# A change to a kernel

A Trainium2 kernel in raw Bass. Each change is traced through the code before it is run; then its result is given, and at the end why.

## The inputs

From the reference program:

~~~python
kernel_name = 'mk_rec_standalone_d1_rec_r8_39ba68'
~~~

The reference program's inputs, by name, type and shape:

~~~text
r_user_emb: float32 [2048, 16]
r_seq1_emb: float32 [2048, 200, 16]
r_target1_emb: float32 [2048, 16]
r_seq2_emb: float32 [2048, 200, 16]
r_target2_emb: float32 [2048, 16]
r_seq1_len: int32 [2048]
r_seq2_len: int32 [2048]
L0_rec_aW1: float32 [64, 16]
L0_rec_ab1: float32 [16]
L0_rec_aal1: float32 [16]
L0_rec_aW2: float32 [16, 8]
L0_rec_ab2: float32 [8]
L0_rec_aal2: float32 [8]
L0_rec_aW3: float32 [8, 1]
L0_rec_ab3: float32 [1]
L0_rec_mW1: float32 [80, 32]
L0_rec_mb1: float32 [32]
L0_rec_mal1: float32 [32]
L0_rec_mW2: float32 [32, 16]
L0_rec_mb2: float32 [16]
L0_rec_mal2: float32 [16]
L0_rec_mW3: float32 [16, 1]
L0_rec_mb3: float32 [1]
~~~

## The kernel

This version passes the check below. Parts that the changes do not touch are left out, as marked.

~~~python
from contextlib import ExitStack
import numpy as np
import concourse.bass as bass
from concourse import mybir
F32 = mybir.dt.float32
BF16 = mybir.dt.bfloat16
I32 = mybir.dt.int32
U16 = mybir.dt.uint16
ALU = mybir.AluOpType
ACT = mybir.ActivationFunctionType
AX_X = mybir.AxisListType.X
P = 128
B, L, D = 2048, 200, 16
AH1, AH2 = 16, 8
MH1, MH2 = 32, 16
TU = 64
NT = 2 * B // TU
NG, NU = 8, 8
COLS = NU * L
HC = COLS // 2
W2C = 2 * L
AJ = AH1 + AH2
PARTS = 3
NI, NA = 4, 2
NK = L // (NA * NI)
NC = 4
KC = -(-NK // NC)
K_OF = [0, KC, 2 * KC, NK - KC]
QJ = 8
TS = NA * KC * QJ
TW, TC, TM = 4, 8, 2
RX = 6
T_HEAD = [0, NT // 2 - 4, NT // 2]
HCOLS = [NU * t for t in T_HEAD]
C_G8 = 0
C_G16 = C_G8 + 8
C_G32 = C_G16 + 4
C_SEL = C_G32 + 4
C_M8 = C_SEL + 3
C_E16 = C_M8 + 64
C_ONE = C_E16 + P
C_IOTA = C_ONE + 256
C_END = C_IOTA + L
# ... lines 44 to 50 left out
K_END = K_B3 + 2
# ... lines 52 to 57 left out
    big = np.zeros((P, C_END), np.float32)
# ... lines 59 to 67 left out
    hot = np.zeros((P, 2, L), np.float32)
# ... lines 69 to 74 left out
def build(nc, tokens_t, tokens_r, targets, lens, heads, params, cbig, chot, y_out):
    bias1_dram = nc.dram_tensor("bias1_parts", (2, 2, PARTS, NT, 4 * 64), BF16).ap()
    bias2_dram = nc.dram_tensor("bias2_parts", (2, 2, PARTS, 2 * NT, 64), BF16).ap()
    mask_dram = nc.dram_tensor("mask_rows", (2, NG, NT, HC), BF16).ap()
    with ExitStack() as ctx:
        def sb(name, shape, dt=F32):
            return ctx.enter_context(nc.sbuf_tensor(name, shape, dt))
        def psum(name, shape):
            return ctx.enter_context(nc.psum_tensor(name, shape, F32))
        def sem(name):
            return ctx.enter_context(nc.semaphore(name))
        big = sb("big", [P, C_END])
        hot = sb("hot", [P, W2C], BF16)
        w16 = sb("w16", [P, N16])
        w2r = sb("w2r", [P, AH2 + 4])
# ... lines 90 to 97 left out
        tT = sb("tT", [P, NT * NU])
        UT = sb("UT", [P, 2, NT // 4, NU])
        Dall = sb("Dall", [P, 3, AJ])
# ... lines 101 to 104 left out
        BDc = sb("BDc", [P, NG * AJ])
# ... lines 106 to 110 left out
        beta1 = sb("beta1", [P, 1])
        W2b = sb("W2b", [P, AH2])
        BD2 = sb("BD2", [P, 32])
# ... lines 114 to 132 left out
        Mc = sb("Mc", [P, 2, 4, 2, 2 * L], BF16)
        pooled = sb("pooled", [P, NT * NU])
        X = sb("X", [P, RX, COLS])
        cb1 = sb("cb1", [P, 2, TC, 256], BF16)
        cb2 = sb("cb2", [P, 2, TC, P], BF16)
        Wt = sb("Wt", [P, 2, AJ * NU])
        Wc = sb("Wc", [P, 2, TW, AJ * NU])
        W = sb("W", [P, 2, TW, 3, 4, AH2 * NU])
        M2 = sb("M2", [P, 2, TM, HC], BF16)
        G1 = sb("G1", [P, 2, 2, HC])
        G2 = sb("G2", [P, 2, HC])
        H2 = sb("H2", [P, 2, HC])
        Hm = sb("Hm", [P, 2, HC])
# ... lines 146 to 152 left out
        x1 = psum("x1", [P, 2, 512])
        x2 = psum("x2", [P, 2, 512])
        sc = psum("sc", [P, 4, 512])
        big_in, hot_in, w16_in, k8_in, w32_in, mw1_in, b1_in, mb_in, lens_in, targets_in, users_in = (
            sem(n) for n in ("big_in", "hot_in", "w16_in", "k8_in", "w32_in", "mw1_in", "b1_in", "mb_in", "lens_in",
                             "targets_in", "users_in"))
        x_in = [sem(f"x_in{k}") for k in range(RX)]
        cb_in = [sem(f"cb_in{k}") for k in range(2)]
        w_in = [sem(f"w_in{k}") for k in range(2)]
        m_in = [sem(f"m_in{k}") for k in range(2)]
        bias_stored, mask_stored, y_stored = sem("bias_stored"), sem("mask_stored"), sem("y_stored")
        dve_chain, pool_chain = sem("dve_chain"), sem("pool_chain")
        dall_ready, t_done, ts_ready, small_done, dj_ready, bdc_ready, c_done = (
            sem(n) for n in ("dall_ready", "t_done", "ts_ready", "small_done", "dj_ready", "bdc_ready", "c_done"))
        w2_in = sem("w2_in")
        first_w = sem("first_w")
        wt_ready, head_scaled, lin2_done, mb_ready = (
            sem(n) for n in ("wt_ready", "head_scaled", "lin2_done", "mb_ready"))
        c2_evac, c3a_ready, c3b_ready, zeroed, bd2_ready, w3_ready, mask_ready, m_ready = (
            sem(n) for n in ("c2_evac", "c3a_ready", "c3b_ready", "zeroed", "bd2_ready", "w3_ready", "mask_ready",
                             "m_ready"))
        wc_ready, l1_done, silu1_done, x2_done, silu2_done, h2_done, hm_done, sc_done, ttr_done = (
            sem(n) for n in ("wc_ready", "l1_done", "silu1_done", "x2_done", "silu2_done", "h2_done", "hm_done",
                             "sc_done", "ttr_done"))
        hid1_done, hid2_done, hid3_done, hsilu1, hsilu2, hgate1, hgate2, ytanh, y_ready = (
            sem(n) for n in ("hid1_done", "hid2_done", "hid3_done", "hsilu1", "hsilu2", "hgate1", "hgate2", "ytanh",
                             "y_ready"))
        def loads_of_weights(group):
            return (group + 1) // 2 if group % 2 else group // 2
        hid1 = x1[:, :, 0:256]
        hid2 = x2[:, 0, 0:256]
        hid3 = x2[0:NG, 1, 0:256]
        block = ctx.enter_context(nc.Block())
        @block.sync
        def _(sp):
            def load_x(t):
                sp.dma_start(X[:, t % RX, :], tokens_t[t]).then_inc(x_in[t % RX], 16)
            def load_biases(group):
                k, ts = group % 2, slice(group * TC, group * TC + TC)
                for r in range(2):
                    sp.dma_start(cb1[64 * r:64 * r + 2 * PARTS, k], bias1_dram[:, r, :, ts]).then_inc(cb_in[k], 16)
                for b in range(2):
                    sp.dma_start(cb2[64 * b:64 * b + 2 * PARTS, k],
                                 bias2_dram[b, :, :, 2 * group * TC:2 * group * TC + 2 * TC]).then_inc(cb_in[k], 16)
            def spread_weights(group):
                k = group % 2
                sp.wait_ge(wc_ready, TW * group + TW)
                for g in range(NG):
                    sp.dma_start(W[16 * g:16 * g + 16, k, :, :, g % 4].rearrange("p t m n -> p (t m) n"),
                                 Wc[16 * g:16 * g + 16, k].rearrange("p t (m n) -> p (t m) n", m=3)
                                 ).then_inc(w_in[k], 16)
            def load_masks(group):
                k, t = group % 2, group * TM
                sp.dma_start(M2[:, k], mask_dram[:, :, t:t + TM].rearrange("c n t m -> (c n) (t m)").unsqueeze(1)
                             .to_broadcast([16, AH2, TM * HC])).then_inc(m_in[k], 16)
            def load_users(n):
                q, j = n // 2, n % 2
                for tp in range(2):
                    at = 64 * j + 16 * tp
                    sp.dma_start(UT[32 * q + 16 * j:32 * q + 16 * j + 16, tp],
                                 heads[at:at + 16, 0:512].rearrange("p (t c) -> p t c", c=32)[:, :, 8 * q:8 * q + 8]
                                 ).then_inc(users_in, 16)
# ... lines 215 to 228 left out
            sp.dma_start(w16[:],
                         params[0:16, 0:N16].unsqueeze(0).to_broadcast([8, 16, N16])).then_inc(w16_in, 16)
            sp.dma_start(tT[:], targets).then_inc(targets_in, 16)
            load_x(0)
            load_x(1)
            sp.wait_ge(c3a_ready, PARTS)
            for c in range(2):
                sp.dma_start(bias1_dram[c].rearrange("r n t m -> t (r n) m"),
                             C3a[c:P:2].rearrange("p r n m -> p (r n) m")).then_inc(bias_stored, 16)
            sp.wait_ge(c3b_ready, PARTS)
            sp.dma_start(bias2_dram.rearrange("b r n t m -> t (b r n) m"),
                         C3b[:].rearrange("p b r n m -> p (b r n) m")).then_inc(bias_stored, 16)
            sp.wait_ge(zeroed, 3)
            sp.wait_ge(bias_stored, 48)
            load_biases(0)
            load_x(2)
            sp.wait_ge(mask_ready, 4)
            for c in range(2):
                sp.dma_start(mask_dram[c].rearrange("n t m -> t n m")[0:TC],
                             Mc[c:2 * TC:2].rearrange("p a g b m -> p (a g) (b m)")).then_inc(mask_stored, 16)
            sp.wait_ge(mask_stored, 32)
            load_masks(0)
            for c in range(2):
                sp.dma_start(mask_dram[c].rearrange("n t m -> t n m")[TC:],
                             Mc[2 * TC + c:P:2].rearrange("p a g b m -> p (a g) (b m)")).then_inc(mask_stored, 16)
            load_masks(1)
            load_biases(1)
            for s in range(NT):
                if s % TC == 0 and s >= TC and s + TC < NT:
                    sp.wait_ge(x2_done, s)
                    load_biases(s // TC + 1)
                if s % TW == 0 and s + TW < NT:
                    if s >= TW:
                        sp.wait_ge(x2_done, s)
                    spread_weights(s // TW + 1)
                if s % TM == 0 and s >= 2 * TM and s < NT:
                    sp.wait_ge(sc_done, s - TM)
                    if s == TC:
                        sp.wait_ge(mask_stored, 64)
                    load_masks(s // TM)
                if s + 3 < NT:
                    if s + 3 >= RX:
                        sp.wait_ge(ttr_done, s + 4 - RX)
# ... lines 272 to 276 left out
            for n in range(2):
                lo, hi = T_HEAD[n] // 2, T_HEAD[n + 1] // 2
                sp.wait_ge(y_ready, n + 1)
                for z in range(2):
                    for j in range(2):
                        row = 2 * j + z
                        sp.dma_start(y_out[row:row + 1, 32 * lo:32 * hi].rearrange("o (t q u) -> (o q) t u", q=4, u=NU),
                                     yo[j:NG:2, z, lo:hi, :]).then_inc(y_stored, 16)
            sp.wait_ge(y_stored, 2 * 16 * 4)
        @block.scalar
        def _(act):
            act.dma_start(big[:], cbig).then_inc(big_in, 16)
            act.dma_start(b1r[:], params[0:1, K_B1:K_END].to_broadcast([P, AH1 + 2])).then_inc(b1_in, 16)
            act.dma_start(k8[:],
                          params[0:8, K_W8:K_W8 + 3].unsqueeze(0).to_broadcast([16, 8, 3])).then_inc(k8_in, 16)
            for b in range(2):
                for m in range(2):
                    at = 64 * b + 32 * m
                    act.dma_start(w2r[at:at + 32, :], params[AH2 * m:AH2 * m + AH2, R_W2:N16].unsqueeze(0)
                                  .to_broadcast([4, AH2, AH2 + 4])).then_inc(w2_in, 16)
            act.dma_start(hot[:].bitcast(U16), chot).then_inc(hot_in, 16)
            for c in range(2):
                act.dma_start(lens2[c:P:2],
                              lens.rearrange("(n v c i) (t g) -> n c i t v g", n=NC, c=2, i=NI, g=NG)[0, c, 0]
                              ).then_inc(lens_in, 16)
            act.wait_ge(big_in, 16)
            nc.scalar.activation(warm[:], big[:, 0:1], ACT.Silu)
            act.wait_ge(c_done, 1)
            for b in range(2):
                nc.scalar.activation(Cf2[:, b], x2[:, b, 0:P].rearrange("p (a r m) -> p r a m", a=2, r=2),
                                     ACT.Identity).then_inc(c2_evac, 1)
            for t in range(TW):
                act.wait_ge(wc_ready, t + 1)
                for g in range(4):
                    last = nc.scalar.activation(W[:, 0, t, :, g, :], Wc[:, 0, t].rearrange("p (m n) -> p m n", m=3),
                                                ACT.Identity, scale=big[:, C_G16 + g:C_G16 + g + 1])
                last.then_inc(first_w, 1)
            for s in range(NT + 1):
                for a in range(2):
                    if s < NT:
                        act.wait_ge(l1_done, 2 * s + a + 1)
                        if s >= 2:
                            act.wait_ge(x2_done, s - 1)
                        nc.scalar.activation(G1[:, s % 2, a].rearrange("p (n m) -> p n m", n=2), x1[:, :, 0:W2C],
                                             ACT.Silu).then_inc(silu1_done, 1)
                    if a == 0 and s >= 1:
                        t = s - 1
                        act.wait_ge(x2_done, t + 1)
                        if t >= 2:
                            act.wait_ge(h2_done, t - 1)
                        nc.scalar.activation(G2[:, t % 2].rearrange("p (n m) -> p n m", n=2), x2[:, :, 0:W2C],
                                             ACT.Silu).then_inc(silu2_done, 1)
            act.wait_ge(mb_in, 48)
            for r in range(2):
                nc.scalar.activation(mb_rows[64 * r:64 * r + 1, 0, :].rearrange("o (g h) -> o g h", h=MH1),
                                     mb_raw[64 * r:64 * r + 1, 0:MH1].unsqueeze(1).to_broadcast([1, 4, MH1]),
                                     ACT.Identity).then_inc(mb_ready, 1)
            nc.scalar.activation(mb_rows[0:1, 1, :].rearrange("o (g h) -> o g h", h=MH2),
                                 mb_raw[0:1, MH1:].unsqueeze(1).to_broadcast([1, 8, MH2]),
                                 ACT.Identity).then_inc(mb_ready, 1)
            for n in range(2):
                cols = slice(HCOLS[n], HCOLS[n + 1])
                act.wait_ge(hid1_done, n + 1)
                nc.scalar.activation(g1[:, :, cols], hid1[:, :, cols], ACT.Silu).then_inc(hsilu1, 1)
                act.wait_ge(hid2_done, n + 1)
                nc.scalar.activation(g2[:, cols], hid2[:, cols], ACT.Silu).then_inc(hsilu2, 1)
                act.wait_ge(hid3_done, n + 1)
                nc.scalar.activation(yt[:, cols], hid3[:, cols], ACT.Tanh, bias=mb3h[0:NG, 0:1],
                                     scale=0.5).then_inc(ytanh, 1)
        @block.vector
        def _(dve):
            count = [0]
            def chain(ins):
                count[0] += 1
                ins.then_inc(dve_chain, 1)
                dve.wait_ge(dve_chain, count[0])
            nc.vector.memset(cb1[:].rearrange("p k t m -> p (k t m)").bitcast(F32), 0.0).then_inc(zeroed, 1)
            nc.vector.memset(cb2[:].rearrange("p k t m -> p (k t m)").bitcast(F32), 0.0).then_inc(zeroed, 1)
            dve.wait_ge(w16_in, 16)
            nc.vector.tensor_tensor(Dall[:, 0, 0:AH1], w16[:, AH1:2 * AH1], w16[:, 2 * AH1:3 * AH1], ALU.subtract)
            nc.vector.tensor_copy(Dall[:, 1, 0:AH1], w16[:, 3 * AH1:4 * AH1])
            nc.vector.tensor_tensor(Dall[:, 2, 0:AH1], w16[:, 0:AH1], w16[:, 2 * AH1:3 * AH1], ALU.add)
            nc.vector.tensor_scalar(A16[:], w16[0:AH1, R_W2:R_W2 + AH2], w16[0:AH1, R_AL1:R_AL1 + 1], None, ALU.mult)
            dve.wait_ge(big_in, 16)
            dve.wait_ge(k8_in, 16)
            nc.vector.tensor_scalar(diag_b2[:], big[0:AH2, C_E16:C_E16 + AH2], k8[0:AH2, 1:2], None,
                                    ALU.mult).then_inc(dall_ready, 1)
            dve.wait_ge(t_done, 1)
            nc.vector.tensor_copy(TS4[:].rearrange("p m n -> p (m n)"), x1[0:AH1, 0, :]).then_inc(ts_ready, 1)
            dve.wait_ge(b1_in, 16)
            nc.vector.tensor_copy(cadd4[:].rearrange("p (m g k) -> p m g k", m=2, g=4),
                                  b1r[:, 0:AH1].rearrange("p (m k) -> p m k", m=2).unsqueeze(2)
                                  .to_broadcast([P, 2, 4, AH2]))
            for m in range(2):
                wide = [P, 2, 4, AH2]
                nc.vector.tensor_tensor(
                    BDc[:, 0:NG * AH1].rearrange("p (r m g k) -> p m r g k", r=2, m=2, g=4)[:, m],
                    big[:, C_G8:C_G8 + NG].rearrange("p (r g) -> p r g", r=2).unsqueeze(3).to_broadcast(wide),
                    Dall[:, 2, AH2 * m:AH2 * m + AH2].unsqueeze(1).unsqueeze(1).to_broadcast(wide), ALU.mult)
            dve.wait_ge(small_done, 1)
            nc.vector.tensor_copy(cadd[:], x1[:, 1, 3 * AH2:4 * AH2])
            chain(nc.vector.tensor_copy(Dall[:, :, AH1:AJ], x1[:, 1, 0:3 * AH2].rearrange("p (m k) -> p m k", m=3)))
            nc.vector.tensor_tensor(BDc[:, NG * AH1:].rearrange("p (g k) -> p g k", g=NG),
                                    big[:, C_G8:C_G8 + NG].unsqueeze(2).to_broadcast([P, NG, AH2]),
                                    Dall[:, 2, AH1:AJ].unsqueeze(1).to_broadcast([P, NG, AH2]),
                                    ALU.mult).then_inc(bdc_ready, 1)
            dve.wait_ge(w2_in, 4 * 16)
            chain(nc.vector.tensor_scalar(beta1[:], w2r[:, AH2 + 2:AH2 + 3], -1.0, 1.0, ALU.mult, ALU.add))
            chain(nc.vector.tensor_scalar(W2b[:], w2r[:, 0:AH2], beta1[:, 0:1], None, ALU.mult))
            nc.vector.tensor_tensor(BD2[:].rearrange("p (g k) -> p g k", g=4),
                                    big[:, C_M8:C_M8 + 64:16].unsqueeze(2).to_broadcast([P, 4, AH2]),
                                    W2b[:].unsqueeze(1).to_broadcast([P, 4, AH2]), ALU.mult).then_inc(bd2_ready, 1)
            dve.wait_ge(c_done, 1)
            chain(nc.vector.tensor_tensor(Cf1[:].rearrange("p r (v m) -> p r v m", v=4),
                                          sc[:, :, 0:P].rearrange("p v (r m) -> p r v m", r=2),
                                          cadd4[:].unsqueeze(1).unsqueeze(1).to_broadcast([P, 2, 4, 4 * AH1]), ALU.add))
            for part in range(PARTS):
                chain(nc.vector.tensor_copy(C3a[:, :, part], Cf1[:]))
                if part < PARTS - 1:
                    chain(nc.vector.tensor_tensor(Cf1[:], Cf1[:], C3a[:, :, part], ALU.subtract))
            dve.nop().then_inc(c3a_ready, PARTS)
            dve.wait_ge(lens_in, 32)
            chain(nc.vector.tensor_copy(lensf[:], lens2[:]))
            for a in range(2):
                for b in range(2):
                    nc.vector.tensor_tensor(
                        Mc[:, a, :, b, :].rearrange("p g (r l) -> p g r l", r=2),
                        big[:, C_IOTA:C_IOTA + L].unsqueeze(1).unsqueeze(1).to_broadcast([P, 4, 2, L]),
                        lensf[:, 2 * a + b, :].rearrange("p (r g) -> p g r", r=2).unsqueeze(3)
                        .to_broadcast([P, 4, 2, L]), ALU.is_lt).then_inc(mask_ready, 1)
            def gate_scales(lo, hi):
                nc.vector.tensor_scalar(is_one[:, lo:hi], al[:, lo:hi], 1.0, 2.0 ** -30, ALU.is_equal, ALU.mult)
                chain(nc.vector.tensor_scalar(beta[:, lo:hi], al[:, lo:hi], -1.0, 1.0, ALU.mult, ALU.add))
                chain(nc.vector.tensor_tensor(beta[:, lo:hi], beta[:, lo:hi], is_one[:, lo:hi], ALU.add))
                chain(nc.vector.reciprocal(inv_beta[:, lo:hi], beta[:, lo:hi]))
                chain(nc.vector.tensor_tensor(ratio[:, lo:hi], al[:, lo:hi], inv_beta[:, lo:hi], ALU.mult))
# ... lines 413 to 422 left out
            chain(nc.vector.reduce_sum(b3c[:], b3t[:], AX_X))
            nc.vector.tensor_scalar(b3s[:], big[:, C_M8:C_M8 + 64], b3c[:, 0:1], None, ALU.mult).then_inc(w3_ready, 1)
            def head_parameters():
                dve.wait_ge(w32_in, 16)
                nc.vector.tensor_copy(al[:, A_M1:A_M1 + 1], w32[:, MH2 + 1:MH2 + 2])
                chain(nc.vector.tensor_copy(al[:, A_M2:A_M2 + 1], w16[:, R_MAL2:R_MAL2 + 1]))
                gate_scales(A_M1, A_M2 + 1)
                nc.vector.tensor_scalar(W2m[:], w32[:, 0:MH2], beta[:, A_M1:A_M1 + 1], None, ALU.mult)
                nc.vector.tensor_tensor(w3m[:], w16[:, R_MW3:R_MW3 + 1], beta[:, A_M2:A_M2 + 1], ALU.mult)
                nc.vector.tensor_scalar(mb3h[:], b1r[:, AH1 + 1:AH1 + 2], 0.5, None, ALU.mult).then_inc(head_scaled, 1)
            for s in range(1, NT + 2):
# ... lines 434 to 443 left out
                if t >= 0:
                    dve.wait_ge(sc_done, t + 1)
                    for u in range(NU):
                        a, b, c = u // 4, u // 2 % 2, u % 2
                        last = nc.vector.tensor_tensor_reduce(
                            out=junk[:, u], in0=sc[:, 2 * c + a, b * L:b * L + L], in1=X[:, t % RX, u * L:u * L + L],
                            scale=1.0, scalar=0.0, op0=ALU.mult, op1=ALU.add,
                            accum_out=pooled[:, t * NU + u:t * NU + u + 1])
                    last.then_inc(ttr_done, 1)
                if s == 12:
                    head_parameters()
                if s == NT + 1:
                    for n in range(2):
                        cols = slice(HCOLS[n], HCOLS[n + 1])
                        dve.wait_ge(hsilu1, n + 1)
                        nc.vector.scalar_tensor_tensor(
                            out=h1[:, :, cols], in0=hid1[:, :, cols], scalar=ratio[:, A_M1:A_M1 + 1],
                            in1=g1[:, :, cols], op0=ALU.mult, op1=ALU.add).then_inc(hgate1, 1)
                        dve.wait_ge(hsilu2, n + 1)
                        nc.vector.scalar_tensor_tensor(
                            out=h2[:, cols], in0=hid2[:, cols], scalar=ratio[:, A_M2:A_M2 + 1],
                            in1=g2[:, cols], op0=ALU.mult, op1=ALU.add).then_inc(hgate2, 1)
                        dve.wait_ge(ytanh, n + 1)
                        nc.vector.tensor_scalar(
                            yo[:, :, T_HEAD[n] // 2:T_HEAD[n + 1] // 2, :].rearrange("p z t u -> p t z u"),
                            yt[:, cols].rearrange("p (t z u) -> p t z u", z=2, u=NU), 0.5, 0.5, ALU.mult,
                            ALU.add).then_inc(y_ready, 1)
        @block.gpsimd
        def _(pool):
            nc.gpsimd.memset(W[:, 1].rearrange("p t m g n -> p (t m g n)"), 0.0).then_inc(zeroed, 1)
            def user_weights(t):
                group = t // TW
                if t >= 2:
                    pool.wait_ge(wc_ready, t - 1)
                if group == 2:
                    pool.wait_ge(first_w, TW)
                elif group > 2:
                    pool.wait_ge(w_in[group % 2], 16 * NG * loads_of_weights(group - 2))
                of_users = tT[:].rearrange("p (v t c) -> p t v c", v=4, c=2)[:, t].unsqueeze(1)
                wide = [P, AJ, 4, 2]
                nc.gpsimd.tensor_tensor(
                    Wt[:, t % 2, :].rearrange("p (j v c) -> p j v c", v=4, c=2), of_users.to_broadcast(wide),
                    Dall[:, 1, :].unsqueeze(2).unsqueeze(3).to_broadcast(wide), ALU.mult).then_inc(wt_ready, 1)
                pool.wait_ge(wt_ready, t + 1)
                nc.gpsimd.tensor_tensor(
                    Wc[:, group % 2, t % TW, :].rearrange("p (j u) -> p j u", u=NU), Wt[:, t % 2, :].rearrange("p (j u) -> p j u", u=NU),
                    Dall[:, 0, :].unsqueeze(2).to_broadcast([P, AJ, NU]), ALU.add).then_inc(wc_ready, 1)
            def head_weights():
                pool.wait_ge(mw1_in, 5 * 16)
                for x in range(5):
                    nc.gpsimd.tensor_tensor(
                        M1[:, x, :].rearrange("p (g h) -> p g h", g=4),
                        big[:, C_G16:C_G16 + 4].unsqueeze(2).to_broadcast([P, 4, MH1]),
                        mw1[:, x, :].unsqueeze(1).to_broadcast([P, 4, MH1]), ALU.mult).then_inc(m_ready, 1)
                pool.wait_ge(head_scaled, 1)
                nc.gpsimd.tensor_tensor(
                    M2h[:].rearrange("p (g h) -> p g h", g=4),
                    big[:, C_G32:C_G32 + 4].unsqueeze(2).to_broadcast([P, 4, MH2]),
                    W2m[:].unsqueeze(1).to_broadcast([P, 4, MH2]), ALU.mult).then_inc(m_ready, 1)
                nc.gpsimd.tensor_tensor(M3[:], big[:, C_G8:C_G8 + NG], w3m[:].to_broadcast([P, NG]),
                                        ALU.mult).then_inc(m_ready, 1)
            pool.wait_ge(targets_in, 16)
            pool.wait_ge(bdc_ready, 1)
            for t in range(TW):
                user_weights(t)
            pool.wait_ge(c2_evac, 2)
            nc.gpsimd.tensor_tensor(
                Cf2[:].rearrange("p b r a (g k) -> p (b r a g) k", k=AH2),
                Cf2[:].rearrange("p b r a (g k) -> p (b r a g) k", k=AH2),
                cadd[:].unsqueeze(1).to_broadcast([P, 32, AH2]), ALU.add).then_inc(pool_chain, 1)
            flat = Cf2[:].rearrange("p b r a m -> p b r (a m)")
            for part in range(PARTS):
                pool.wait_ge(pool_chain, 2 * part + 1)
                nc.gpsimd.tensor_copy(C3b[:, :, :, part], flat).then_inc(c3b_ready, 1)
                if part < PARTS - 1:
                    pool.wait_ge(c3b_ready, part + 1)
                    nc.gpsimd.tensor_tensor(flat, flat, C3b[:, :, :, part], ALU.subtract).then_inc(pool_chain, 2)
            for t in range(TW, 2 * TW):
                user_weights(t)
            for t in range(NT):
                pool.wait_ge(m_in[t // TM % 2], 16 * (t // TM // 2 + 1))
                pool.wait_ge(h2_done, t + 1)
                if t >= 2:
                    pool.wait_ge(sc_done, t - 1)
                nc.gpsimd.tensor_tensor(Hm[:, t % 2], H2[:, t % 2], M2[:, t // TM % 2, t % TM], ALU.mult).then_inc(hm_done, 1)
                if t + 2 * TW < NT:
                    user_weights(t + 2 * TW)
                if t == 16:
                    head_weights()
        @block.tensor
        def _(pe):
            mm = nc.tensor.matmul
            whole = dict(start=True, stop=True)
            one = big[0:1, C_ONE:C_ONE + 256]
            pe.wait_ge(dall_ready, 1)
            for m in range(3):
                mm(x1[0:AH1, 0, m * P:m * P + P], Dall[0:AH1, m, 0:AH1], big[0:AH1, C_E16:C_E16 + P], **whole)
            pe.wait_ge(b1_in, 16)
            mm(x1[0:AH1, 0, 3 * P:4 * P], b1r[0:1, 0:AH1], one[:, 0:P], **whole).then_inc(t_done, 1)
            pe.wait_ge(ts_ready, 1)
            for m in range(4):
                mm(x1[:, 1, m * AH2:m * AH2 + AH2], TS4[:, m, :], A16[:], start=True, stop=m < 3)
            mm(x1[:, 1, 3 * AH2:4 * AH2], big[0:AH2, C_ONE:C_ONE + P], diag_b2[:], start=False,
               stop=True).then_inc(small_done, 1)
            pe.wait_ge(targets_in, 16)
            pe.wait_ge(bdc_ready, 1)
            for v in range(4):
                mm(sc[:, v, 0:P], tT[:, v * P:v * P + P], BDc[:, 0:P], **whole)
                last = mm(x2[:, v % 2, 64 * (v // 2):64 * (v // 2) + 64], tT[:, v * P:v * P + P], BDc[:, P:], **whole)
            last.then_inc(c_done, 1)
            pe.wait_ge(hot_in, 16)
            def weights(t, r, u, m):
                return W[64 * r:64 * r + 64, t // TW % 2, t % TW, m].rearrange("p g (k u) -> p (g k) u", u=NU)[:, :, u]
            def layer1(t, a):
                for b in range(2):
                    for m in range(2):
                        at, col = 64 * b + 32 * m, 128 * a + 64 * b + 32 * m
                        for r in range(2):
                            mm(x1[at:at + 32, r, 0:W2C], cb1[64 * r:64 * r + 64, t // TC % 2, t % TC, col:col + 32],
                               hot[64 * r:64 * r + 64, :], start=True, stop=False, skip_group_check=True)
                for c in range(2):
                    for b in range(2):
                        for m in range(2):
                            at, u = 64 * b + 32 * m, 4 * a + 2 * b + c
                            for r in range(2):
                                last = mm(x1[at:at + 32, r, c * L:c * L + L], weights(t, r, u, m),
                                          X[64 * r:64 * r + 64, t % RX, u * L:u * L + L], start=False, stop=c == 1,
                                          skip_group_check=True)
                last.then_inc(l1_done, 1)
            def linear2(t, r, b, **flags):
                for c in range(2):
                    for a in range(2):
                        q, u = 2 * c + a, 4 * a + 2 * b + c
                        last = mm(x2[32 * q:32 * q + 32, b, r * L:r * L + L], weights(t, r, u, 2),
                           X[64 * r:64 * r + 64, t % RX, u * L:u * L + L], skip_group_check=True, **flags)
                return last
            def layer2_crossed(t):
                for r in range(2):
                    last = linear2(t, r, 1 - r, start=True, stop=False)
                last.then_inc(lin2_done, 1)
            def layer2(t):
                for q in range(4):
                    for b in range(2):
                        mm(x2[32 * q:32 * q + 32, b, 0:W2C],
                           cb2[64 * b:64 * b + 64, t // TC % 2, t % TC, 32 * q:32 * q + 32], hot[64 * b:64 * b + 64, :],
                           start=False, stop=False, skip_group_check=True)
                for r in range(2):
                    linear2(t, r, r, start=False, stop=False)
                for c in range(2):
                    for a in range(2):
                        q = 2 * c + a
                        for b in range(2):
                            last = mm(x2[32 * q:32 * q + 32, b, 0:W2C].rearrange("p (r l) -> p r l", r=2),
                                      BD2[64 * b:64 * b + 64, :],
                                      G1[64 * b:64 * b + 64, t % 2, a].rearrange("p (r c l) -> p r c l", r=2, c=2)
                                      [:, :, c, :], start=False, stop=True, skip_group_check=True)
                last.then_inc(x2_done, 1)
            def score(t):
                for r in range(2):
                    for q in range(4):
                        mm(sc[64 * r:64 * r + 64, q, 0:W2C].rearrange("p (b l) -> p b l", b=2),
                           b3s[32 * q:32 * q + 32, :],
                           M2[32 * q:32 * q + 32, t // TM % 2, t % TM, :].rearrange("p (b r l) -> p b r l", b=2, r=2)[:, :, r, :],
                           start=True, stop=False, skip_group_check=True)
                for r in range(2):
                    for q in range(4):
                        last = mm(sc[64 * r:64 * r + 64, q, 0:W2C].rearrange("p (b l) -> p b l", b=2),
                                  W3s[32 * q:32 * q + 32, :],
                                  Hm[32 * q:32 * q + 32, t % 2, :].rearrange("p (b r l) -> p b r l", b=2, r=2)
                                  [:, :, r, :], start=False, stop=True, skip_group_check=True)
                last.then_inc(sc_done, 1)
            def head1(n):
                ts, cols = slice(T_HEAD[n], T_HEAD[n + 1]), slice(HCOLS[n], HCOLS[n + 1])
# ... lines 617 to 636 left out
            def head2(n):
                cols = slice(HCOLS[n], HCOLS[n + 1])
                mm(hid2[:, cols], mb_rows[0:1, 1, :], one[:, 0:HCOLS[n + 1] - HCOLS[n]], start=True, stop=False,
                   skip_group_check=True)
                pe.wait_ge(hgate1, n + 1)
                for r in range(2):
                    last = mm(hid2[64 * r:64 * r + 64, cols], M2h[:], h1[:, r, cols], start=False, stop=True,
                              skip_group_check=True)
                last.then_inc(hid2_done, 1)
            def head3(n):
                cols = slice(HCOLS[n], HCOLS[n + 1])
                pe.wait_ge(hgate2, n + 1)
                mm(hid3[:, cols], M3[:], h2[:, cols], **whole).then_inc(hid3_done, 1)
            for s in range(NT + 2):
                if 1 <= s <= NT:
                    t = s - 1
                    if t == 0:
                        pe.wait_ge(c2_evac, 2)
                    else:
                        pe.wait_ge(h2_done, t)
                    layer2_crossed(t)
                if s < NT:
                    pe.wait_ge(x_in[s % RX], 16 * (s // RX + 1))
                    if s < TW:
                        pe.wait_ge(first_w, s + 1)
                    elif s % TW == 0:
                        pe.wait_ge(w_in[s // TW % 2], 16 * NG * loads_of_weights(s // TW))
                    if s % TC == 0:
                        pe.wait_ge(cb_in[s // TC % 2], 64 * (s // TC // 2 + 1))
                    if s >= 1:
                        pe.wait_ge(silu1_done, 2 * s)
                    layer1(s, 0)
                if 1 <= s <= NT:
                    t = s - 1
                    if t == 0:
                        pe.wait_ge(bd2_ready, 1)
                    pe.wait_ge(lin2_done, t + 1)
                    pe.wait_ge(silu1_done, 2 * t + 2)
                    layer2(t)
                if s < NT:
                    pe.wait_ge(silu1_done, 2 * s + 1)
                    layer1(s, 1)
                if s == NT:
                    pe.wait_ge(users_in, 16 * 16)
                    pe.wait_ge(mb_ready, 3)
                    pe.wait_ge(m_ready, 7)
                    pe.wait_ge(ttr_done, NT // 2 + T_HEAD[1])
                    head1(0)
                if s >= 2:
                    t = s - 2
                    if t == 0:
                        pe.wait_ge(w3_ready, 1)
                    else:
                        pe.wait_ge(ttr_done, t)
                    pe.wait_ge(hm_done, t + 1)
                    score(t)
# ... lines 693 to 700 left out
def kernel(**inputs):
# ... lines 702 to 704 left out
    big, rep, hot = shape_constants()
    params = rep
    w1 = a["aW1"].reshape(4, D, AH1)
    def put(at, *columns):
        for c in columns:
            c = c.reshape(len(c), -1)
            params[:len(c), at:at + c.shape[1]] = c
            at += c.shape[1]
# ... lines 713 to 732 left out
    arrays = {
# ... lines 734 to 736 left out
        "lens": np.tile(np.repeat(of_users, NI, axis=0), (NC, 1)),
# ... lines 738 to 742 left out
    args = [nc.dram_tensor(f"in_{k}", v.shape, mybir.dt.from_np(v.dtype), kind="ExternalInput").ap()
            for k, v in arrays.items()]
    y = nc.dram_tensor("y", (4, 512), F32, kind="ExternalOutput").ap()
# ... lines 746 to 749 left out
~~~

## The check

Each version is built for the chip and then run in the instruction-level simulator with its race detector on. The run must end, and the outputs must be finite and agree with the reference within bounds. A version can fail by a data race, a semaphore race, a deadlock, NaN or inf, wrong values, a read of memory that it has not written, or a refusal by the build. The simulator fills memory that was never written with NaN and refuses most reads of bytes that still belong to an earlier tile. The race detector takes semaphore waits and drains, with what follows from them, as order. Queue order serves between TensorE's matmuls and transposes, except in the row-tile case below; on another engine it does not order a compute instruction's write after an earlier compute instruction's read, whatever the distance. It also counts as data races, when nothing orders them, two engines on one PSUM bank and 32-partition quadrant, reads included; two matmuls from different row tiles of one tiling mode into one bank and quadrant; and two Pool instructions in which different Q7 cores both read or both write the same 16 partitions, the cores being counted from each operand's start partition. A wait on an engine's compute instruction covers its earlier compute instructions. Most reads of SBUF or PSUM bytes last written under another tensor's name are refused, padding included.

## Change 1, to the kernel above

~~~diff
--- before.py
+++ after.py
@@ -29,6 +29,8 @@
 QJ = 8
 TS = NA * KC * QJ
 TW, TC, TM = 4, 8, 2
+RW, RC, RM = 3, 2, 3
+LEAD = 3 * TW
 RX = 6
 T_HEAD = [0, NT // 2 - 4, NT // 2]
 HCOLS = [NU * t for t in T_HEAD]
@@ -133,12 +135,12 @@
         Mc = sb("Mc", [P, 2, 4, 2, 2 * L], BF16)
         pooled = sb("pooled", [P, NT * NU])
         X = sb("X", [P, RX, COLS])
-        cb1 = sb("cb1", [P, 2, TC, 256], BF16)
-        cb2 = sb("cb2", [P, 2, TC, P], BF16)
+        cb1 = sb("cb1", [P, RC, TC, 256], BF16)
+        cb2 = sb("cb2", [P, RC, TC, P], BF16)
         Wt = sb("Wt", [P, 2, AJ * NU])
-        Wc = sb("Wc", [P, 2, TW, AJ * NU])
-        W = sb("W", [P, 2, TW, 3, 4, AH2 * NU])
-        M2 = sb("M2", [P, 2, TM, HC], BF16)
+        Wc = sb("Wc", [P, RW, TW, AJ * NU])
+        W = sb("W", [P, RW, TW, 3, 4, AH2 * NU])
+        M2 = sb("M2", [P, RM, TM, HC], BF16)
         G1 = sb("G1", [P, 2, 2, HC])
         G2 = sb("G2", [P, 2, HC])
         H2 = sb("H2", [P, 2, HC])
@@ -157,15 +159,15 @@
             sem(n) for n in ("big_in", "hot_in", "w16_in", "k8_in", "w32_in", "mw1_in", "b1_in", "mb_in", "lens_in",
                              "targets_in", "users_in"))
         x_in = [sem(f"x_in{k}") for k in range(RX)]
-        cb_in = [sem(f"cb_in{k}") for k in range(2)]
-        w_in = [sem(f"w_in{k}") for k in range(2)]
-        m_in = [sem(f"m_in{k}") for k in range(2)]
+        cb_in = [sem(f"cb_in{k}") for k in range(RC)]
+        w_in = [sem(f"w_in{k}") for k in range(RW)]
+        m_in = [sem(f"m_in{k}") for k in range(RM)]
         bias_stored, mask_stored, y_stored = sem("bias_stored"), sem("mask_stored"), sem("y_stored")
         dve_chain, pool_chain = sem("dve_chain"), sem("pool_chain")
         dall_ready, t_done, ts_ready, small_done, dj_ready, bdc_ready, c_done = (
             sem(n) for n in ("dall_ready", "t_done", "ts_ready", "small_done", "dj_ready", "bdc_ready", "c_done"))
         w2_in = sem("w2_in")
-        first_w = sem("first_w")
+        first_w, bdc1_ready, c1_done = sem("first_w"), sem("bdc1_ready"), sem("c1_done")
         wt_ready, head_scaled, lin2_done, mb_ready = (
             sem(n) for n in ("wt_ready", "head_scaled", "lin2_done", "mb_ready"))
         c2_evac, c3a_ready, c3b_ready, zeroed, bd2_ready, w3_ready, mask_ready, m_ready = (
@@ -178,7 +180,7 @@
             sem(n) for n in ("hid1_done", "hid2_done", "hid3_done", "hsilu1", "hsilu2", "hgate1", "hgate2", "ytanh",
                              "y_ready"))
         def loads_of_weights(group):
-            return (group + 1) // 2 if group % 2 else group // 2
+            return group // RW + (group % RW > 0)
         hid1 = x1[:, :, 0:256]
         hid2 = x2[:, 0, 0:256]
         hid3 = x2[0:NG, 1, 0:256]
@@ -188,21 +190,21 @@
             def load_x(t):
                 sp.dma_start(X[:, t % RX, :], tokens_t[t]).then_inc(x_in[t % RX], 16)
             def load_biases(group):
-                k, ts = group % 2, slice(group * TC, group * TC + TC)
+                k, ts = group % RC, slice(group * TC, group * TC + TC)
                 for r in range(2):
                     sp.dma_start(cb1[64 * r:64 * r + 2 * PARTS, k], bias1_dram[:, r, :, ts]).then_inc(cb_in[k], 16)
                 for b in range(2):
                     sp.dma_start(cb2[64 * b:64 * b + 2 * PARTS, k],
                                  bias2_dram[b, :, :, 2 * group * TC:2 * group * TC + 2 * TC]).then_inc(cb_in[k], 16)
-            def spread_weights(group):
-                k = group % 2
+            def spread_weights(group, quarter):
+                k = group % RW
                 sp.wait_ge(wc_ready, TW * group + TW)
-                for g in range(NG):
+                for g in range(2 * quarter, 2 * quarter + 2):
                     sp.dma_start(W[16 * g:16 * g + 16, k, :, :, g % 4].rearrange("p t m n -> p (t m) n"),
                                  Wc[16 * g:16 * g + 16, k].rearrange("p t (m n) -> p (t m) n", m=3)
                                  ).then_inc(w_in[k], 16)
             def load_masks(group):
-                k, t = group % 2, group * TM
+                k, t = group % RM, group * TM
                 sp.dma_start(M2[:, k], mask_dram[:, :, t:t + TM].rearrange("c n t m -> (c n) (t m)").unsqueeze(1)
                              .to_broadcast([16, AH2, TM * HC])).then_inc(m_in[k], 16)
             def load_users(n):
@@ -229,8 +231,9 @@
             sp.dma_start(w16[:],
                          params[0:16, 0:N16].unsqueeze(0).to_broadcast([8, 16, N16])).then_inc(w16_in, 16)
             sp.dma_start(tT[:], targets).then_inc(targets_in, 16)
+            sp.wait_ge(big_in, 16)
+            sp.wait_ge(k8_in, 16)
             load_x(0)
-            load_x(1)
             sp.wait_ge(c3a_ready, PARTS)
             for c in range(2):
                 sp.dma_start(bias1_dram[c].rearrange("r n t m -> t (r n) m"),
@@ -241,31 +244,36 @@
             sp.wait_ge(zeroed, 3)
             sp.wait_ge(bias_stored, 48)
             load_biases(0)
-            load_x(2)
+            load_x(1)
             sp.wait_ge(mask_ready, 4)
             for c in range(2):
                 sp.dma_start(mask_dram[c].rearrange("n t m -> t n m")[0:TC],
                              Mc[c:2 * TC:2].rearrange("p a g b m -> p (a g) (b m)")).then_inc(mask_stored, 16)
+            for quarter in range(4):
+                spread_weights(1, quarter)
             sp.wait_ge(mask_stored, 32)
-            load_masks(0)
+            for group in range(2):
+                load_masks(group)
+            load_x(2)
             for c in range(2):
                 sp.dma_start(mask_dram[c].rearrange("n t m -> t n m")[TC:],
                              Mc[2 * TC + c:P:2].rearrange("p a g b m -> p (a g) (b m)")).then_inc(mask_stored, 16)
-            load_masks(1)
             load_biases(1)
             for s in range(NT):
-                if s % TC == 0 and s >= TC and s + TC < NT:
-                    sp.wait_ge(x2_done, s)
-                    load_biases(s // TC + 1)
-                if s % TW == 0 and s + TW < NT:
-                    if s >= TW:
-                        sp.wait_ge(x2_done, s)
-                    spread_weights(s // TW + 1)
-                if s % TM == 0 and s >= 2 * TM and s < NT:
-                    sp.wait_ge(sc_done, s - TM)
-                    if s == TC:
+                if s + 4 < NT and s % TM == 0:
+                    if s // TM + 2 >= RM:
+                        sp.wait_ge(sc_done, s + 4 - RM * TM)
+                    if s + 4 == TC:
                         sp.wait_ge(mask_stored, 64)
-                    load_masks(s // TM)
+                    load_masks(s // TM + 2)
+                group, quarter = (s + 5) // TW, (s + 5) % TW
+                if 2 <= group < NT // TW:
+                    if quarter == 0 and group >= RW:
+                        sp.wait_ge(x2_done, TW * (group + 1 - RW))
+                    spread_weights(group, quarter)
+                if s % TC == 3 and s > TC and s + 5 < NT:
+                    sp.wait_ge(x2_done, s + 5 - TC)
+                    load_biases((s + 5) // TC)
                 if s + 3 < NT:
                     if s + 3 >= RX:
                         sp.wait_ge(ttr_done, s + 4 - RX)
@@ -361,18 +369,19 @@
             dve.wait_ge(k8_in, 16)
             nc.vector.tensor_scalar(diag_b2[:], big[0:AH2, C_E16:C_E16 + AH2], k8[0:AH2, 1:2], None,
                                     ALU.mult).then_inc(dall_ready, 1)
+            for m in range(2):
+                wide = [P, 2, 4, AH2]
+                ins = nc.vector.tensor_tensor(
+                    BDc[:, 0:NG * AH1].rearrange("p (r m g k) -> p m r g k", r=2, m=2, g=4)[:, m],
+                    big[:, C_G8:C_G8 + NG].rearrange("p (r g) -> p r g", r=2).unsqueeze(3).to_broadcast(wide),
+                    Dall[:, 2, AH2 * m:AH2 * m + AH2].unsqueeze(1).unsqueeze(1).to_broadcast(wide), ALU.mult)
+            ins.then_inc(bdc1_ready, 1)
             dve.wait_ge(t_done, 1)
             nc.vector.tensor_copy(TS4[:].rearrange("p m n -> p (m n)"), x1[0:AH1, 0, :]).then_inc(ts_ready, 1)
             dve.wait_ge(b1_in, 16)
             nc.vector.tensor_copy(cadd4[:].rearrange("p (m g k) -> p m g k", m=2, g=4),
                                   b1r[:, 0:AH1].rearrange("p (m k) -> p m k", m=2).unsqueeze(2)
                                   .to_broadcast([P, 2, 4, AH2]))
-            for m in range(2):
-                wide = [P, 2, 4, AH2]
-                nc.vector.tensor_tensor(
-                    BDc[:, 0:NG * AH1].rearrange("p (r m g k) -> p m r g k", r=2, m=2, g=4)[:, m],
-                    big[:, C_G8:C_G8 + NG].rearrange("p (r g) -> p r g", r=2).unsqueeze(3).to_broadcast(wide),
-                    Dall[:, 2, AH2 * m:AH2 * m + AH2].unsqueeze(1).unsqueeze(1).to_broadcast(wide), ALU.mult)
             dve.wait_ge(small_done, 1)
             nc.vector.tensor_copy(cadd[:], x1[:, 1, 3 * AH2:4 * AH2])
             chain(nc.vector.tensor_copy(Dall[:, :, AH1:AJ], x1[:, 1, 0:3 * AH2].rearrange("p (m k) -> p m k", m=3)))
@@ -380,13 +389,7 @@
                                     big[:, C_G8:C_G8 + NG].unsqueeze(2).to_broadcast([P, NG, AH2]),
                                     Dall[:, 2, AH1:AJ].unsqueeze(1).to_broadcast([P, NG, AH2]),
                                     ALU.mult).then_inc(bdc_ready, 1)
-            dve.wait_ge(w2_in, 4 * 16)
-            chain(nc.vector.tensor_scalar(beta1[:], w2r[:, AH2 + 2:AH2 + 3], -1.0, 1.0, ALU.mult, ALU.add))
-            chain(nc.vector.tensor_scalar(W2b[:], w2r[:, 0:AH2], beta1[:, 0:1], None, ALU.mult))
-            nc.vector.tensor_tensor(BD2[:].rearrange("p (g k) -> p g k", g=4),
-                                    big[:, C_M8:C_M8 + 64:16].unsqueeze(2).to_broadcast([P, 4, AH2]),
-                                    W2b[:].unsqueeze(1).to_broadcast([P, 4, AH2]), ALU.mult).then_inc(bd2_ready, 1)
-            dve.wait_ge(c_done, 1)
+            dve.wait_ge(c1_done, 1)
             chain(nc.vector.tensor_tensor(Cf1[:].rearrange("p r (v m) -> p r v m", v=4),
                                           sc[:, :, 0:P].rearrange("p v (r m) -> p r v m", r=2),
                                           cadd4[:].unsqueeze(1).unsqueeze(1).to_broadcast([P, 2, 4, 4 * AH1]), ALU.add))
@@ -395,6 +398,12 @@
                 if part < PARTS - 1:
                     chain(nc.vector.tensor_tensor(Cf1[:], Cf1[:], C3a[:, :, part], ALU.subtract))
             dve.nop().then_inc(c3a_ready, PARTS)
+            dve.wait_ge(w2_in, 4 * 16)
+            chain(nc.vector.tensor_scalar(beta1[:], w2r[:, AH2 + 2:AH2 + 3], -1.0, 1.0, ALU.mult, ALU.add))
+            chain(nc.vector.tensor_scalar(W2b[:], w2r[:, 0:AH2], beta1[:, 0:1], None, ALU.mult))
+            nc.vector.tensor_tensor(BD2[:].rearrange("p (g k) -> p g k", g=4),
+                                    big[:, C_M8:C_M8 + 64:16].unsqueeze(2).to_broadcast([P, 4, AH2]),
+                                    W2b[:].unsqueeze(1).to_broadcast([P, 4, AH2]), ALU.mult).then_inc(bd2_ready, 1)
             dve.wait_ge(lens_in, 32)
             chain(nc.vector.tensor_copy(lensf[:], lens2[:]))
             for a in range(2):
@@ -470,15 +479,15 @@
                             ALU.add).then_inc(y_ready, 1)
         @block.gpsimd
         def _(pool):
-            nc.gpsimd.memset(W[:, 1].rearrange("p t m g n -> p (t m g n)"), 0.0).then_inc(zeroed, 1)
+            nc.gpsimd.memset(W[:, 1:].rearrange("p k t m g n -> p (k t m g n)"), 0.0).then_inc(zeroed, 1)
             def user_weights(t):
                 group = t // TW
                 if t >= 2:
                     pool.wait_ge(wc_ready, t - 1)
-                if group == 2:
+                if t == RW * TW:
                     pool.wait_ge(first_w, TW)
-                elif group > 2:
-                    pool.wait_ge(w_in[group % 2], 16 * NG * loads_of_weights(group - 2))
+                elif group > RW:
+                    pool.wait_ge(w_in[group % RW], 16 * NG * loads_of_weights(group - RW))
                 of_users = tT[:].rearrange("p (v t c) -> p t v c", v=4, c=2)[:, t].unsqueeze(1)
                 wide = [P, AJ, 4, 2]
                 nc.gpsimd.tensor_tensor(
@@ -486,7 +495,7 @@
                     Dall[:, 1, :].unsqueeze(2).unsqueeze(3).to_broadcast(wide), ALU.mult).then_inc(wt_ready, 1)
                 pool.wait_ge(wt_ready, t + 1)
                 nc.gpsimd.tensor_tensor(
-                    Wc[:, group % 2, t % TW, :].rearrange("p (j u) -> p j u", u=NU), Wt[:, t % 2, :].rearrange("p (j u) -> p j u", u=NU),
+                    Wc[:, group % RW, t % TW, :].rearrange("p (j u) -> p j u", u=NU), Wt[:, t % 2, :].rearrange("p (j u) -> p j u", u=NU),
                     Dall[:, 0, :].unsqueeze(2).to_broadcast([P, AJ, NU]), ALU.add).then_inc(wc_ready, 1)
             def head_weights():
                 pool.wait_ge(mw1_in, 5 * 16)
@@ -518,16 +527,20 @@
                 if part < PARTS - 1:
                     pool.wait_ge(c3b_ready, part + 1)
                     nc.gpsimd.tensor_tensor(flat, flat, C3b[:, :, :, part], ALU.subtract).then_inc(pool_chain, 2)
-            for t in range(TW, 2 * TW):
+            ahead = 2 * TW
+            for t in range(TW, ahead):
                 user_weights(t)
             for t in range(NT):
-                pool.wait_ge(m_in[t // TM % 2], 16 * (t // TM // 2 + 1))
+                pool.wait_ge(m_in[t // TM % RM], 16 * (t // TM // RM + 1))
                 pool.wait_ge(h2_done, t + 1)
                 if t >= 2:
                     pool.wait_ge(sc_done, t - 1)
-                nc.gpsimd.tensor_tensor(Hm[:, t % 2], H2[:, t % 2], M2[:, t // TM % 2, t % TM], ALU.mult).then_inc(hm_done, 1)
-                if t + 2 * TW < NT:
-                    user_weights(t + 2 * TW)
+                nc.gpsimd.tensor_tensor(Hm[:, t % 2], H2[:, t % 2], M2[:, t // TM % RM, t % TM],
+                                        ALU.mult).then_inc(hm_done, 1)
+                for _ in range(2):
+                    if ahead < min(NT, t + 1 + LEAD):
+                        user_weights(ahead)
+                        ahead += 1
                 if t == 16:
                     head_weights()
         @block.tensor
@@ -540,26 +553,29 @@
                 mm(x1[0:AH1, 0, m * P:m * P + P], Dall[0:AH1, m, 0:AH1], big[0:AH1, C_E16:C_E16 + P], **whole)
             pe.wait_ge(b1_in, 16)
             mm(x1[0:AH1, 0, 3 * P:4 * P], b1r[0:1, 0:AH1], one[:, 0:P], **whole).then_inc(t_done, 1)
+            pe.wait_ge(targets_in, 16)
+            pe.wait_ge(bdc1_ready, 1)
+            for v in range(4):
+                last = mm(sc[:, v, 0:P], tT[:, v * P:v * P + P], BDc[:, 0:P], **whole)
+            last.then_inc(c1_done, 1)
             pe.wait_ge(ts_ready, 1)
             for m in range(4):
                 mm(x1[:, 1, m * AH2:m * AH2 + AH2], TS4[:, m, :], A16[:], start=True, stop=m < 3)
             mm(x1[:, 1, 3 * AH2:4 * AH2], big[0:AH2, C_ONE:C_ONE + P], diag_b2[:], start=False,
                stop=True).then_inc(small_done, 1)
-            pe.wait_ge(targets_in, 16)
             pe.wait_ge(bdc_ready, 1)
             for v in range(4):
-                mm(sc[:, v, 0:P], tT[:, v * P:v * P + P], BDc[:, 0:P], **whole)
                 last = mm(x2[:, v % 2, 64 * (v // 2):64 * (v // 2) + 64], tT[:, v * P:v * P + P], BDc[:, P:], **whole)
             last.then_inc(c_done, 1)
             pe.wait_ge(hot_in, 16)
             def weights(t, r, u, m):
-                return W[64 * r:64 * r + 64, t // TW % 2, t % TW, m].rearrange("p g (k u) -> p (g k) u", u=NU)[:, :, u]
+                return W[64 * r:64 * r + 64, t // TW % RW, t % TW, m].rearrange("p g (k u) -> p (g k) u", u=NU)[:, :, u]
             def layer1(t, a):
                 for b in range(2):
                     for m in range(2):
                         at, col = 64 * b + 32 * m, 128 * a + 64 * b + 32 * m
                         for r in range(2):
-                            mm(x1[at:at + 32, r, 0:W2C], cb1[64 * r:64 * r + 64, t // TC % 2, t % TC, col:col + 32],
+                            mm(x1[at:at + 32, r, 0:W2C], cb1[64 * r:64 * r + 64, t // TC % RC, t % TC, col:col + 32],
                                hot[64 * r:64 * r + 64, :], start=True, stop=False, skip_group_check=True)
                 for c in range(2):
                     for b in range(2):
@@ -585,7 +601,7 @@
                 for q in range(4):
                     for b in range(2):
                         mm(x2[32 * q:32 * q + 32, b, 0:W2C],
-                           cb2[64 * b:64 * b + 64, t // TC % 2, t % TC, 32 * q:32 * q + 32], hot[64 * b:64 * b + 64, :],
+                           cb2[64 * b:64 * b + 64, t // TC % RC, t % TC, 32 * q:32 * q + 32], hot[64 * b:64 * b + 64, :],
                            start=False, stop=False, skip_group_check=True)
                 for r in range(2):
                     linear2(t, r, r, start=False, stop=False)
@@ -603,7 +619,7 @@
                     for q in range(4):
                         mm(sc[64 * r:64 * r + 64, q, 0:W2C].rearrange("p (b l) -> p b l", b=2),
                            b3s[32 * q:32 * q + 32, :],
-                           M2[32 * q:32 * q + 32, t // TM % 2, t % TM, :].rearrange("p (b r l) -> p b r l", b=2, r=2)[:, :, r, :],
+                           M2[32 * q:32 * q + 32, t // TM % RM, t % TM, :].rearrange("p (b r l) -> p b r l", b=2, r=2)[:, :, r, :],
                            start=True, stop=False, skip_group_check=True)
                 for r in range(2):
                     for q in range(4):
@@ -660,9 +676,9 @@
                     if s < TW:
                         pe.wait_ge(first_w, s + 1)
                     elif s % TW == 0:
-                        pe.wait_ge(w_in[s // TW % 2], 16 * NG * loads_of_weights(s // TW))
+                        pe.wait_ge(w_in[s // TW % RW], 16 * NG * loads_of_weights(s // TW))
                     if s % TC == 0:
-                        pe.wait_ge(cb_in[s // TC % 2], 64 * (s // TC // 2 + 1))
+                        pe.wait_ge(cb_in[s // TC % RC], 64 * (s // TC // RC + 1))
                     if s >= 1:
                         pe.wait_ge(silu1_done, 2 * s)
                     layer1(s, 0)
~~~

### Trace

1. Hunks in order.
 - Constants: RW=3, RC=2, RM=3, LEAD=12.
 - Buffers: Wc, W and M2 grow to three slots; cb1 and cb2 stay at two. The `w_in` and `m_in` lists grow to three; `bdc1_ready` and `c1_done` are new.
 - `loads_of_weights` is rewritten for RW. Slot indices in `load_biases`, `spread_weights` and `load_masks` move to RC, RW and RM; the spread is cut into quarters.
 - SP start-up: waits on `big_in` and `k8_in`, later `load_x` calls, spread of group 1 before the loop, masks 0 and 1 before the loop.
 - SP loop: masks are loaded at lead 4 under a new `sc_done` wait; weights at lead 5; biases at s%8==3.
 - DVE: the two BDc multiplies move before `wait_ge(t_done, 1)`; the BD2 block moves after `c3a_ready`; the Cf1 wait becomes `c1_done`.
 - Pool: memset of W[:,1:]; Wc guards for RW; up to two `user_weights` per tile.
 - PE: the `sc` head matmuls move before `ts_ready`; slot indices follow RW, RC and RM.

2. Space. NT=64 and HC=800. W grows by 4*3*4*64*4 = 12288 bytes, Wc by 4*192*4 = 3072, M2 by 2*800*2 = 3200, together 18560 bytes per partition. The printed large tensors (X 38400, W 36864, G1 12800, Mc 12800, M2 9600, Wc 9216 and the rest) come to about 162 KB. Some declarations are left out, so the total cannot be formed; nothing printed points to an overflow.

3. Does the new DVE/PE start-up order deadlock? DVE increments `dall_ready`, then `bdc1_ready`, then waits on `t_done`. PE waits `dall_ready`, `b1_in`, increments `t_done`, waits `targets_in` and `bdc1_ready`, increments `c1_done`, then waits `ts_ready`. Each DVE increment precedes the DVE wait that depends on it. SP issues `targets` before its new waits, and `big` and `k8` are issued by ACT without a prior wait. There is no cycle.

4. What orders the moved BDc multiplies after their source? They read `Dall[:, 2, AH2 * m:AH2 * m + AH2]`, written by `nc.vector.tensor_tensor(Dall[:, 2, 0:AH1], ...)`, which carries no increment. Between them stand two DVE operations (A16, diag_b2) and waits on `big_in` and `k8_in`, which are DMA semaphores. Formerly `wait_ge(t_done, 1)` closed this, since PE's `t_done` follows DVE's `dall_ready`. That wait now comes after the read. The Trainium skill's VectorE page says the drain does not make a same-engine read-after-write safe without a semaphore, though it measured one intervening operation as removing the stale read. The distance here is two operations, so the race detector may or may not report it. The suspicion stays open as a possible early data race.

5. PSUM on the moved `sc` matmuls: PE writes `sc` while DVE may read x1 bank 0 for TS4. The tensors differ, so the banks differ. Cf1 waits `c1_done`, which sits on the last `sc` matmul. DVE later writes BDc columns 128 onward, while those matmuls read columns 0 to 127. This closes.

6. Weights. Group 1: SP waits `zeroed` 3, so the memset of slots 1 and 2 is done, and `wc_ready` 8. PE at s=4 waits w_in[1] ≥ 128*1; the eight DMAs of 16 give 128. Group 2 begins at s=3 ((3+5)//4=2) with `wc_ready` 12; Pool makes tiles 8 and 9 at t=0 and 10 and 11 at t=1. Group 3 begins at s=7 and waits `x2_done` 4*(3+1-3)=4, which covers slot 0's tiles 0 to 3. Group 4 at s=11 waits 8, covering group 1. The counts for groups 3, 4, 6 are 1, 2, 2, and agree with the loads. On Pool, tile 12 waits `first_w` 4 before Wc slot 0 is rewritten, and tile 16 waits w_in[1] ≥ 128. The weight ring holds.

7. Biases: s=11 loads group 2 into slot 0 after `x2_done` 16-8=8, so tiles 0 to 7 are done. PE at s=16 waits cb_in[0] ≥ 64*2. The last is s=51, group 7, waiting 48. This closes.

8. Masks: is slot reuse covered? The new code is
`if s // TM + 2 >= RM: sp.wait_ge(sc_done, s + 4 - RM * TM)` followed by `load_masks(s // TM + 2)`.
 - s=0: group 2, slot 2, first use, no wait needed. Its tiles 4 and 5 lie in the first eight, covered by `mask_stored` 32.
 - s=2: group 3, slot 3%3=0, which holds group 0 (tiles 0 and 1). Their readers are Pool's Hm at t=0 and 1 and the b3s matmuls in score(0) and score(1), finished only at `sc_done` 2. The wait is `sc_done` ≥ 2+4-6 = 0, satisfied at once.
 - s=4: group 4, slot 1, holds tiles 2 and 3 and needs `sc_done` 4; the wait gives 2.
 - s=58: group 31, slot 1, holds group 28, tiles 56 and 57; it needs 58 and waits 56.
 The formula yields the first tile of the old group, where the last tile plus one is required: short by TM=2 every time. The old code, `wait_ge(sc_done, s - TM)` with old tiles s-4 and s-3, was exact.

9. Does any other SP wait supply the order at s=2? Between `load_masks(0)` and s=2 SP runs `load_masks(1)`, `load_x(2)`, the second mask stores, `load_biases(1)`, `load_masks(2)` at s=0, and `load_x(3)` and `load_x(4)`, which have s+3 < RX and hence no `ttr_done` wait. At s=0 and s=1, (s+5)//4 is 1, so no weight wait occurs. None of these waits on `m_in`, `hm_done` or `sc_done`. Lines 272 to 276 are left out; they finish the `load_x` branch, and a mask wait hidden there is not assumed.

10. Consequence at s=2: the DMA of group 3 writes `M2[:, 0]` with nothing ordering it after the DMA of group 0 writing the same bytes. The Trainium skill's DMA page says two DMAs through one queue are not ordered; only the completion semaphore orders them. It is equally unordered with Pool's `Hm` multiply reading `M2[:, 0, 0]` and PE's score(0) matmuls. That is a data race on SBUF.

11. Side effect: both DMAs increment `m_in[0]`, while Pool waits `m_in[0]` ≥ 16 for tile 0. The wait can be met by a mixture of the two, so a semaphore race sits beside the data race. The overwritten masks would also give wrong values for tiles 0 and 1 on a schedule where DMAs outrun the tiles.

12. Weighing. The fault present on every schedule is step 8: the M2 slot is rewritten while its old contents are unread, from s=2 on. The semaphore mixture in step 11 follows from the same lines and could be named instead. Step 4 lies earlier in time and, if reported, is also a data race. The forecast is a failure by a data race.

Verdict before the run: it fails with a data race (chance of passing: 4 in 100).

### Result

The version failed with a data race.

~~~text
RaceCondition: Single-core race (core 0)
READ(Dall) without proper synchronization with prior op WRITE(Dall) which is DVE instruction #5, but this READ is only synchronized with DVE instructions through #0.
Prior Instruction I-1150 : DVE TensorTensor out=[dt.float32@Dall_set+48:[[72, 128], [1, 16]]] in=[dt.float32@w16_set:[[76, 128], [1, 16]], dt.float32@w16_set+32:[[76, 128], [1, 16]]] op=AluOpType.add 
Current Instruction I-1155 : DVE TensorTensor out=[dt.float32@BDc_set:[[192, 128], [64, 2], [1, 32]]] in=[dt.float32@big_set:[[667, 128], [1, 8], [0, 8]], dt.float32@Dall_set+48:[[72, 128], [0, 2], [0, 4], [1, 8]]] op=AluOpType.mult 
~~~

## Trying a fix

Step 4 found it: I-1150, DVE instruction #5, is the add into `Dall[:, 2, 0:AH1]`; I-1155 is the moved `BDc` multiply, which must wait on that add. Chaining the add supplies this. Step 8's mask wait is also short, needing `sc_done` of `s + 6 - RM * TM`.

~~~diff
--- before.py
+++ after.py
@@ -263,5 +263,5 @@
                 if s + 4 < NT and s % TM == 0:
                     if s // TM + 2 >= RM:
-                        sp.wait_ge(sc_done, s + 4 - RM * TM)
+                        sp.wait_ge(sc_done, s + 4 + TM - RM * TM)
                     if s + 4 == TC:
                         sp.wait_ge(mask_stored, 64)
@@ -364,5 +364,5 @@
             nc.vector.tensor_tensor(Dall[:, 0, 0:AH1], w16[:, AH1:2 * AH1], w16[:, 2 * AH1:3 * AH1], ALU.subtract)
             nc.vector.tensor_copy(Dall[:, 1, 0:AH1], w16[:, 3 * AH1:4 * AH1])
-            nc.vector.tensor_tensor(Dall[:, 2, 0:AH1], w16[:, 0:AH1], w16[:, 2 * AH1:3 * AH1], ALU.add)
+            chain(nc.vector.tensor_tensor(Dall[:, 2, 0:AH1], w16[:, 0:AH1], w16[:, 2 * AH1:3 * AH1], ALU.add))
             nc.vector.tensor_scalar(A16[:], w16[0:AH1, R_W2:R_W2 + AH2], w16[0:AH1, R_AL1:R_AL1 + 1], None, ALU.mult)
             dve.wait_ge(big_in, 16)
~~~

The chained add completes before both moved multiplies, and `count` keeps later `dve_chain` waits in step. The mask wait becomes `sc_done` of `s`, after the old slot's last score. Tile `s + 1`, needed for that score, already has its X, weights and biases issued, so no cycle shows. The remaining risk is a hidden fault in left-out lines, which weighs little. Chance of passing: 85 in 100.

The patched version passed the check.

The run confirms that both edits together satisfy the check; the patched version was not run on a chip. The chained add cures the reported pair. It makes `A16` and `diag_b2` wait for the add; `dve.wait_ge(dall_ready, 1)` before the moved loop would also serve. The mask edit was not tested alone. It keeps the lead of four tiles over the loop index, and SP's later loads now come behind `sc_done` of `s`.

## Why change 1 failed

The rule that decides is the check's: only waits and drains, with what follows from them, order a read after a write on DVE. `dve.wait_ge(big_in, 16)` and `dve.wait_ge(k8_in, 16)` wait on DMAs and order nothing after the write.

In the passing kernel the multiplies stood after `dve.wait_ge(t_done, 1)`. `diag_b2` raises `dall_ready`, PE waits for it and then raises `t_done`, so that wait covered the write.

On a chip, harm is doubtful. The VectorE page says the DRAIN that follows every DVE op does not make such a read safe, but that one intervening DVE operation removed the stale read where measured. Here `A16` and `diag_b2` both intervene. This pair was not run on a chip.

The trace in hindsight. The lead cause was the wrong one: step 12 put the masks first, and the run reported the pair of step 4.

Step 4 found that pair with the right two intervening operations. It is false at "may or may not report it": no wait or drain orders the pair, so the detector must report it. Step 12 is false where "The fault present on every schedule is step 8" leaves `Dall` as "if reported": that pair is unordered on every schedule too. Nor is the M2 slot rewritten unread on every schedule: what holds on each is only that no printed wait orders the new load after the old slot's last reads.

Steps 8 to 11 hold on recount of the printed lines. No run reported the mask fault. The patched version removes it: at s=2, group 3 waits for `sc_done` 2, and at s=58, group 31 waits for 58. Step 9 leaves unseen lines open.

To carry over. When a read on an engine other than TensorE is moved above a wait, check whether that wait was also what ordered the read after an earlier write on the same engine; intervening instructions there, and waits on DMAs that no wait or drain orders after that write, do not count for this detector.
